# A change to a kernel

A Trainium2 kernel in raw Bass. Each change is traced through the code before it is run; then its result is given, and at the end why.

## The inputs

From the reference program:

~~~python
kernel_name = 'mk_adaln_ffn_d1_seqx_r4_e369a4'
~~~

The reference program's inputs, by name, type and shape:

~~~text
x: float32 [4, 512, 512]
itok_B_0_3: int32 [4]
L0_cond_W_base: float32 [512, 512]
L0_cond_Wt: float32 [512, 512]
L0_cond_A: float32 [4, 16, 512]
L0_cond_B_w: float32 [4, 512, 16]
L0_cond_Wp: float32 [512, 512]
L0_cond_scaling: float32 [4]
L0_ffn_gate_w: float32 [16, 512]
L0_ffn_w_gate: float32 [16, 352, 512]
L0_ffn_w_up: float32 [16, 352, 512]
L0_ffn_w_down: float32 [16, 512, 352]
~~~

## The kernel

This version passes the check below. Parts that the changes do not touch are left out, as marked.

~~~python
from contextlib import ExitStack, contextmanager, nullcontext
import concourse.bass as bass
from concourse import mybir
P = 128
F32 = mybir.dt.float32
F32R = mybir.dt.float32r
BF16 = mybir.dt.bfloat16
I32 = mybir.dt.int32
U32 = mybir.dt.uint32
ALU = mybir.AluOpType
ACT = mybir.ActivationFunctionType
AX_X = mybir.AxisListType.X
NBATCH, SEQ, H = 4, 512, 512
NADAPT, RANK = 4, 16
NEXP, INTER, TOPK = 16, 352, 2
NTOK = NBATCH * SEQ
KH = H // P
RR = NADAPT * RANK
CH = NTOK // P
CPB = CH // NBATCH
# ... lines 21 to 25 left out
TQ = 48
# ... lines 27 to 29 left out
EW = GUW + DW
PARTS = {"gu": (0, GUW), "dn": (GUW, DW)}
G2 = 2 * NEXP
Z2 = 2 * RANK
WG = Z2 + G2
WIDE = WG + 32
ZK = 3 * Z2
TABS = 5
# ... lines 38 to 46 stand in the diff
N_LEAD, N_COPY, N_SOON = 9, 5, 4
T_RETIRE = (NFULL + 3, NFULL + 9)
Q = 32
N_FREE = 3
N_EARLY, C_FLOOR, N_AHEAD = 2, 12, 5
C_SECOND, N_LATE = CH - 1, 3
ROW_GU, ROW_DN = 2816, 2048
W_NEW, W_SLOT = NEXP, 2 * NEXP
SKIP = 4096
C_ID, C_IQ, C_TOK, C_ADP, C_AT, C_BEF, C_TOP, C_RNK, C_SEL, C_SCL, C_GT, C_IDS, CW = (
# ... lines 57 to 63 stand in the diff
        arena0 = -(-nc.sbuf_base // 64) * 64
        arena_size = nc.sbuf_usable_end // 64 * 64 - arena0
        def region(start, size):
            at = [start]
            def place(name, shape, dt):
                nbytes = 2 if dt == BF16 else 4
                for s in shape[1:]:
                    nbytes *= s
                nbytes = -(-nbytes // 32) * 32
                assert at[0] + nbytes <= start + size, (name, at[0] + nbytes - start - size)
                t = nc.alloc_sbuf_tensor_at(name, shape, dt, offset=arena0 + at[0])
                at[0] += nbytes
                return t
            return place
        SLOT = EW * 4
        o_hi, o_lo, o_raw = 0, NSPLIT * SLOT, 2 * NSPLIT * SLOT
# ... lines 80 to 83 left out
        weights = region(0, o_b)
        w_hi = weights("w_hi", [P, NSPLIT * EW], F32R)
# ... lines 86 to 106 stand in the diff
        r_raw0 = region(o_raw, SLOT)
        rc = r_raw0("rc", [P, RW], F32)
        tri = r_raw0("tri", [P, P], BF16)
        ones = r_raw0("ones", [P, P], BF16)
        go_back = r_raw0("go_back", [P, NEXP, CH], BF16)
# ... lines 112 to 117 stand in the diff
        t2 = r_t("t2", [P, CH, NEXP], F32)
        sums = r_t("sums", [P, CH], F32)
        cc = [r_t(f"cc{i}", [P, CH], F32) for i in range(8)]
        slot_f, place_f, tile_f = [r_t(n, [P, NSEL], F32) for n in ("slot_f", "place_f", "tile_f")]
        slot_i, part_i = [r_t(n, [P, NSEL], I32) for n in ("slot_i", "part_i")]
        wd = r_t("wd", [P, 4, NEXP], F32)
# ... lines 124 to 141 stand in the diff
        r_y = region(o_b, KH * H * 4)
        r_e = region(o_b + KH * H * 4, 2 * KH * H * 4)
# ... lines 144 to 158 left out
        w_base_hi, w_base_lo = [r_w(n, [P, KH, H], F32R) for n in ("w_base_hi", "w_base_lo")]
        cs = r_c("cs", [P, CW], F32)
# ... lines 161 to 170 left out
        T_WORD, T_REX, NTAB = range(3)
        T_TILES, T_RUNS, T_NEED = NEXP, NEXP + 1, NEXP + 2
        toks = r_c("toks", [P, N_EARLY], F32)
        need = r_c("need", [1, N_EARLY], F32)
        tabs = r_c("tabs", [1, NTAB, TQ], I32)
        warm = region(o_b + B_SIZE - WARM * 2, WARM * 2)("warm", [P, WARM], BF16)
# ... lines 177 to 188 stand in the diff
        m_p, m_qt, m_q, m_qg, m_g, m_lt, m_lg, m_rk, m_tb = [
            sem("m_" + n) for n in ("p", "qt", "q", "qg", "g", "lt", "lg", "rk", "tb")]
        m_qs = sem("m_qs")
        m_y = sem("m_y")
        a_p, a_q, a_qt, a_ghi, a_lt, a_exp = [sem("a_" + n) for n in ("p", "q", "qt", "ghi", "lt", "exp")]
        a_xhi, v_xlo = sem("a_xhi"), sem("v_xlo")
        a_whi, v_wlo = sem("a_whi"), sem("v_wlo")
        a_z, v_z, a_qs = sem("a_z"), sem("v_z"), sem("a_qs")
        a_y = sem("a_y")
        v_mask, v_pick, v_qpick, v_qlo, v_q, v_mqg, v_gpad, v_glo = [
            sem("v_" + n) for n in ("mask", "pick", "qpick", "qlo", "q", "mqg", "gpad", "glo")]
        v_sh, v_cho, v_w12, v_ohq, v_ohm, v_tab, v_idx, v_w, v_gidx = [
            sem("v_" + n) for n in ("sh", "cho", "w12", "ohq", "ohm", "tab", "idx", "w", "gidx")]
        v_zero, v_per = sem("v_zero"), sem("v_per")
        d_fill = sem("d_fill")
        v_tok, m_need, v_need = sem("v_tok"), sem("m_need"), sem("v_need")
        p_warm = sem("p_warm")
        v_wd, m_wd = sem("v_wd"), sem("m_wd")
        v_chain = sem("v_chain")
        d_w = {part: sem(f"d_{part}") for part in PARTS}
        d_xs = [sem(f"d_xs{i}") for i in range(NXS)]
        v_xr = sem("v_xr")
        d_g = [sem(f"d_g{i}") for i in range(NXG)]
        d_s = [sem(f"d_s{i}") for i in range(NYS)]
        p_turn = sem("p_turn")
        a_gu, a_dn, v_gu, v_dn = sem("a_gu"), sem("a_dn"), sem("v_gu"), sem("v_dn")
# ... lines 215 to 220 stand in the diff
            if t < surely.get(eng.engine, NFULL):
                yield
# ... lines 223 to 249 left out
        def split_weights(e, count, t, word, part, own, first=0):
            gu = part == "gu"
            off, n = PARTS[part]
            act = own is a_gu or own is a_dn
# ... lines 254 to 260 stand in the diff
                split_part(e, act, (NRAW - 1) * EW + off + first, off + first, n - first, own)
                return
            run, new, src, dst = word
            fresh = new > 0 if t < surely.get(e.engine, NFULL) else new * W_SLOT * 2 + count > W_SLOT * 2 + t
# ... lines 265 to 274 left out
        def split_part(e, act, src, dst, n, own):
            raw, hi = w_raw[:, bass.ds(src, n)], w_hi[:, bass.ds(dst, n)]
            if act:
                e.activation(hi, raw, ACT.Copy).then_inc(own, 1)
            else:
                e.tensor_tensor(w_lo[:, bass.ds(dst, n)], raw, hi, ALU.subtract).then_inc(own, 1)
        @blk.sync
        def _(e):
            def load(dst, src, s):
                e.dma_start(dst, src).then_inc(s, 16)
            halves = [slice(i * KH // 2, (i + 1) * KH // 2) for i in range(2)]
# ... lines 286 to 305 stand in the diff
                if c < NBATCH:
                    rows = slice(c * SEQ, (c + 1) * SEQ)
                    e.dma_start(out[rows, :], x[rows, :]).then_inc(d_out[c], 16)
                if c == NBATCH:
                    rows = slice(C_FLOOR * P, NTOK)
                    e.dma_start(y_dram[rows, :], x[rows, :]).then_inc(d_fill, 16)
                if c == C_FLOOR:
                    e.wait_ge(d_fill, 16)
                e.wait_ge(a_y, c + 1)
                e.dma_start(y_dram[c * P:(c + 1) * P, :], y_st[c % NYST][:]).then_inc(d_y[c % NYST], 16)
# ... lines 316 to 359 left out
        def _(e):
            def k_sum(dst, pairs, first=True, last=True):
# ... lines 362 to 465 stand in the diff
                e.wait_ge(a_z, 2 * (b + 1))
# ... lines 467 to 483 stand in the diff
                    mm = e.transpose(bank[7][0:1, (2 + i) * P:(3 + i) * P], words_f[:, i:i + 1], ident)
                mm.then_inc(m_wd, 1)
            def need_turn():
                e.wait_ge(v_tok, 1)
                for i in range(N_EARLY):
                    mm = e.transpose(bank[7][0:1, i * P:(i + 1) * P], toks[:, i:i + 1], ident)
                mm.then_inc(m_need, 1)
            def slot_tables(dst, first, n):
                for j in range(NSEL):
                    mm = e.matmul(dst[:, 0:n * TQ], oh_m[:, j],
                                  oh_q[:, j, first:first + n].rearrange("p a n -> p (a n)"),
                                  start=j == 0, stop=j == NSEL - 1)
                mm.then_inc(m_tb, 1)
            def x_turn(e, count, t):
                with in_use(e, count, t):
                    e.wait_ge(d_g[t % NXG], 16 * (t // NXG + 1))
                    if t == 0:
                        e.wait_ge(a_y, CH - NYST + 1)
                    if t >= 1:
                        e.wait_ge(v_xt, t)
                    for k in range(KH):
# ... lines 505 to 522 stand in the diff
                        ranks()
                    if (c, k) == AT_TABLES:
# ... lines 525 to 536 left out
            def h_turn(t):
                with in_use(e, count, t):
# ... lines 539 to 543 left out
                    for k in range(KI):
                        w = P if k < KI - 1 else ILAST
                        mm = e.transpose(bank[1][0:w, k * P:(k + 1) * P], hh[t % 2][:, k * P:k * P + w], ident)
                    mm.then_inc(m_ht, 1)
            def gate_up(t):
                with in_use(e, count, t):
                    run, _, _, at = words[t]
                    if t == 0:
                        e.wait_ge(a_y, CH - 1)
                        e.wait_ge(v_idx, 1)
                    if t == 1:
                        e.wait_ge(a_y, CH)
# ... lines 556 to 559 left out
                    for k in range(KH):
# ... lines 561 to 564 left out
                        hi, lo = (v[t % 2][:, k * P:(k + 1) * P] for v in (xt_hi, xt_lo))
                        trio = ((hi, w_hi), (hi, w_lo), (lo, w_hi))
                        pairs = [(s, i) for i in range(3) for s in range(2)]
                        for s, i in sorted(pairs) if k == KH - 1 and gate_first(t) else pairs:
                            a, w = trio[i]
                            mm = e.matmul(bank[2 + 2 * s + t % 2][:, 0:INTER], a,
                                          w[:, bass.ds(at + (k * GU + s * INTER), INTER)],
                                          start=k == 0 and i == 0, stop=k == KH - 1 and i == 2)
                            if k == KH - 1 and (s, i) == (0, 2) and gate_first(t):
                                mm.then_inc(m_ga, 1)
                    mm.then_inc(m_gu, 1)
            def down(t):
                with in_use(e, count, t):
# ... lines 578 to 590 left out
                    for j, (k, i) in enumerate(order):
# ... lines 592 to 597 left out
                        mm = e.matmul(bank[6 + t % 2][:], a[t % 2][0:n, k * P:(k + 1) * P],
                                      w[0:n, bass.ds(at + (GUW + k * H), H)], start=j == 0, stop=j == 3 * KI - 1)
                    mm.then_inc(m_dn, 1)
# ... lines 601 to 621 left out
                    if t >= 2:
                        down(t - 1)
# ... lines 624 to 653 stand in the diff
                e.wait_ge(m_y, c + 1)
                if c >= NYST:
                    e.wait_ge(d_y[c % NYST], 16 * (c // NYST))
                e.activation(y_st[c % NYST][:], bank[c % 4][:], ACT.Copy).then_inc(a_y, 1)
            def x_evac(t):
                with in_use(e, count, t):
                    if t < N_PE:
                        e.wait_ge(m_xt, t + 1)
                    else:
                        e.wait_ge(v_xr, t - N_PE + 1)
# ... lines 664 to 683 stand in the diff
            y_stage(3)
            e.activation(first_silu[:], cs[:, C_ID:C_ID + 1], ACT.Silu)
            for c in range(4, CH):
                y_stage(c)
# ... lines 688 to 695 left out
            def h_evac(t):
                with in_use(e, count, t):
# ... lines 698 to 700 left out
                    e.activation(ht_hi[t % 2][:], bank[1][:, 0:KI * P], ACT.Copy).then_inc(a_ht, 1)
            def silu(t):
                with in_use(e, count, t):
# ... lines 704 to 707 left out
                    for i in range(NYST - 1) if t == 0 else ():
                        e.wait_ge(d_y[i], 16 * (CH // NYST))
# ... lines 710 to 712 left out
            def y_weighted(t):
                with in_use(e, count, t):
# ... lines 715 to 719 left out
                    e.activation(ys[t % NYS][:], bank[6 + t % 2][:], ACT.Copy, scale=wtab[:, t:t + 1]).then_inc(a_ys, 1)
# ... lines 721 to 760 left out
        def _(e):
            done = [0]
            def step(ins):
                done[0] += 1
                ins.then_inc(v_chain, 1)
                e.wait_ge(v_chain, done[0])
            def over_e(v):
                return v.unsqueeze(2).to_broadcast([P, CH, NEXP])
# ... lines 769 to 819 stand in the diff
            e.memset(go_back[:, :, 1:CH], 1.0).then_inc(v_chain, 1)
            e.memset(go_back[:, :, 0:1], 0.0).then_inc(v_chain, 1)
            done[0] += 4
            sh, ex, t1, oh1, oh2, sh2, rank = rt
            mx, r1, m2, r2, sm, e1, e2, den = cc
            rev = over_c(rc[:, R_REV:R_REV + NEXP])
# ... lines 826 to 832 stand in the diff
            step(e.scalar_tensor_tensor(t1[:], sh[:], 0.0, rev, ALU.is_ge, ALU.mult))
            step(e.tensor_reduce(r1[:], t1[:], AX_X, ALU.max))
            step(e.tensor_tensor(oh1[:], rev, over_e(r1[:]), ALU.is_equal))
            step(e.scalar_tensor_tensor(sh2[:], oh1[:], -3.0e38, sh[:], ALU.mult, ALU.add))
# ... lines 837 to 839 left out
            step(e.tensor_reduce(r2[:], t1[:], AX_X, ALU.max))
            step(e.tensor_tensor(oh2[:], rev, over_e(r2[:]), ALU.is_equal))
            e.tensor_tensor(chosen[:], oh1[:].rearrange("p c n -> p n c"), oh2[:].rearrange("p c n -> p n c"), ALU.add).then_inc(v_cho, 1)
# ... lines 843 to 848 stand in the diff
                step(e.tensor_reduce(sums[:], ex[:], AX_X, ALU.add))
                step(e.tensor_tensor(t2[:], ex[:], oh1[:], ALU.mult))
                step(e.tensor_reduce(w_top[0][:], t2[:], AX_X, ALU.add))
# ... lines 852 to 854 left out
            def token_weights():
# ... lines 856 to 860 left out
                e.tensor_tensor(w12[:, 0:CH], w1[:], w_one[:], ALU.mult).then_inc(v_chain, 1)
# ... lines 862 to 864 left out
                step(e.tensor_tensor(w_rest[0][:], w12[:], w_part[0][:], ALU.subtract))
                step(e.tensor_copy(w_part[1][:], w_rest[0][:]))
                step(e.tensor_tensor(w_rest[1][:], w_rest[0][:], w_part[1][:], ALU.subtract))
# ... lines 868 to 874 stand in the diff
            cum = rc[:, R_CUM:R_CUM + 256].rearrange("p (a n) -> p a n", n=NEXP)
            step(e.tensor_tensor(t1[:], ntile.unsqueeze(1).to_broadcast([P, NEXP, NEXP]), cum, ALU.mult))
            step(e.tensor_reduce(end, t1[:], AX_X, ALU.add))
# ... lines 878 to 882 left out
            at, prev, top = (cs[:, c:c + 1] for c in (C_AT, C_BEF, C_TOP))
            step(e.tensor_scalar(has, ntile, 0.0, None, ALU.is_gt))
            e.scalar_tensor_tensor(g2[:, 0], end, at, has, ALU.is_le, ALU.mult).then_inc(v_chain, 1)
            e.scalar_tensor_tensor(g2[:, 1], end, prev, has, ALU.is_le, ALU.mult).then_inc(v_chain, 1)
# ... lines 887 to 889 left out
            e.tensor_reduce(ce, t1[:], AX_X, ALU.add).then_inc(v_chain, 1)
# ... lines 891 to 896 left out
            e.tensor_reduce(of16, g2[:, 1], AX_X, ALU.add).then_inc(v_chain, 1)
# ... lines 898 to 927 left out
            def weigh(i):
                e.tensor_tensor(oh_q[:, :, 2 + i], where, wide(w_part[i][:]), ALU.mult).then_inc(v_chain, 1)
# ... lines 930 to 936 left out
            for k in range(TOPK):
                ks = slice(k * CH, (k + 1) * CH)
# ... lines 939 to 1043 left out
        def _(e):
# ... lines 1045 to 1059 left out
            def scatter(t):
                with in_use(e, count, t):
                    late = range(max(t - N_FREE + 1, 0), t)
                    done = {u: 16 * (u // NYS + 1) for u in late}
                    if t >= NYS + N_FREE:
                        first = table(e, T_WORD, t, 0, W_SLOT * NSPLIT - 1) & W_NEW
# ... lines 1066 to 1076 left out
            for t in range(N_EARLY):
                top = table(e, T_REX, T_NEED + t, C_FLOOR * P - 1, NTOK - 1) & (NTOK - 1)
# ... lines 1079 to 1101 left out
def kernel(**inputs):
# ... lines 1103 to 1105 left out
    get = {k: np.asarray(v) for k, v in inputs.items()}
    def chunks(a):
        return a.reshape(KH, P, -1).transpose(1, 0, 2)
    cst = np.zeros((P, CW), np.float32)
# ... lines 1110 to 1116 left out
    low, rank = np.arange(P) // RR, np.arange(P) % RANK
    cst[:, C_RNK:C_RNK + RANK] = rank[:, None] == np.arange(RANK)
    cst[:, C_SEL:C_SEL + ZK] = (rank[:, None] == np.arange(ZK) % RANK) & (low[:, None] == np.arange(ZK) // (2 * Z2))
    rcst = np.zeros((P, RW), np.float32)
# ... lines 1121 to 1128 left out
    xin = x.reshape(NBATCH, SEQ, KH, P).transpose(0, 3, 2, 1)
# ... lines 1130 to 1133 left out
    cst[:, C_SCL] = np.tile(np.repeat(get["L0_cond_scaling"], RANK), P // RR)
    cst[:, C_GT:C_GT + KH * NEXP] = gt.reshape(P, -1)
    wt, wpt = chunks(get["L0_cond_Wt"]), chunks(get["L0_cond_Wp"].T)
    head, head2 = [np.concatenate([a.reshape(P, -1), w[:, :KH // 2].reshape(P, -1)], axis=1) for a, w in ((at, wt), (bw, wpt))]
# ... lines 1138 to 1140 left out
    dn = np.zeros((NEXP, KI * P, H), np.float32)
    dn[:, :INTER] = get["L0_ffn_w_down"].transpose(0, 2, 1)
    dn = dn.reshape(NEXP, KI, P, H).transpose(0, 2, 1, 3).reshape(NEXP, P, DW)
# ... lines 1144 to 1150 stand in the diff
    nc = bacc.Bacc("TRN2", target_bir_lowering=False, num_devices=1)
    aps = {k: nc.dram_tensor(k, v.shape, mybir.dt.from_np(v.dtype), kind="ExternalInput").ap() for k, v in arrays.items()}
    out = nc.dram_tensor("out", (NTOK, H), F32, kind="ExternalOutput").ap()
    build(nc, out=out, **aps)
    r = run_bass_kernel_spmd(nc, [arrays], core_ids=[0])
    return r.results[0]["out"].reshape(NBATCH, SEQ, H)
~~~

## The check

Each version is built for the chip and then run in the instruction-level simulator with its race detector on. The run must end, and the outputs must be finite and agree with the reference within bounds. A version can fail by a data race, a semaphore race, a deadlock, NaN or inf, wrong values, a read of memory that it has not written, or a refusal by the build. The simulator fills memory that was never written with NaN and refuses most reads of bytes that still belong to an earlier tile.

## Change 1, to the kernel above

~~~diff
--- before.py
+++ after.py
@@ -38,9 +38,9 @@
 NRAW, NSPLIT = 2, 3
 HEAD = KH * RR + KH // 2 * H
 WARM = 256
-N_WARM0 = 20
+N_WARM0 = 16
 C_WORDS, C_LOAD, C_SPLIT = 8, 7, 10
-AT_TURN, AT_RANKS, AT_TABLES, AT_NEED, AT_X = (3, 3), (6, 0), (12, 1), (12, 3), (CH - 1, 2)
+AT_TURN, AT_RANKS, AT_TABLES, AT_NEED, AT_X = (4, 0), (6, 1), (12, 1), (12, 3), (CH - 1, 2)
 NYST = 4
 NXG, NYS = 8, 4
 N_PE, NXS = 7, 4
@@ -57,7 +57,7 @@
     0, P, P + TQ, *(P + TQ + CH + i for i in range(5)),
     *(P + TQ + CH + 4 + RANK + i for i in (0, P, P + 1, P + 1 + KH * NEXP, P + 1 + KH * NEXP + NBATCH)))
 R_TRI, R_ONE, R_REV, R_THR, R_CUM, R_TH3, R_IM, RW = 0, P, 2 * P, 2 * P + 16, 2 * P + 32, 2 * P + 288, 2 * P + 293, 3 * P + 293
-def build(nc, cst, rcst, head, head2, wt, wpt, wb, wbt, xin, x, wall, out):
+def build(nc, cst, rcst, lead, head, head2, wt, wpt, wb, xin, x, wall, out):
     with ExitStack() as ctx:
         def sem(name):
             return ctx.enter_context(nc.semaphore(name))
@@ -86,21 +86,21 @@
         w_lo = weights("w_lo", [P, NSPLIT * EW], F32R)
         w_raw = weights("w_raw", [P, NRAW * EW], F32)
         r_hi0 = region(o_hi, SLOT)
-        x_st = [r_hi0(f"x_st{i}", [P, KH, SEQ], F32) for i in range(2)]
+        lead_sb = r_hi0("lead_sb", [P, KH, 2, SEQ], F32)
         r_hi12 = region(o_hi + SLOT, 2 * SLOT)
         x_hi = r_hi12("x_hi", [P, NBATCH, KH, SEQ], F32R)
         oh_m = region(o_hi + SLOT, KH * SEQ * 4)("oh_m", [P, NSEL, P], BF16)
         r_raw1 = region(o_raw + SLOT, SLOT)
+        x_st2 = r_raw1("x_st2", [P, KH, SEQ], F32)
         head_sb = r_raw1("head_sb", [P, HEAD], F32)
         wt_sb = r_raw1("wt_sb", [P, KH // 2, H], F32)
-        head2_sb = r_raw1("head2_sb", [P, HEAD], F32)
+        x_st3 = region(o_raw + SLOT + KH * SEQ * 4, KH * SEQ * 4)("x_st3", [P, KH, SEQ], F32)
         r_lo0 = region(o_lo, SLOT)
         wpt_sb = r_lo0("wpt_sb", [P, KH // 2, H], F32)
-        at_s = head_sb[:, 0:KH * RR].rearrange("p (k r) -> p k r", r=RR)
-        bw_in = head2_sb[:, 0:KH * RR].rearrange("p (k r) -> p k r", r=RR)
-        bw_s = r_lo0("bw_s", [P, KH, P], F32)
         gt_s = r_lo0("gt_s", [P, KH, NBATCH, NEXP], F32)
         wb_sb = r_lo0("wb_sb", [P, KH, H], F32)
+        q_sum = r_lo0("q_sum", [RR, H], F32)
+        fold = r_lo0("fold", [P, RR], F32)
         r_lo12 = region(o_lo + SLOT, 2 * SLOT)
         x_lo = r_lo12("x_lo", [P, NBATCH, KH, SEQ], F32R)
         oh_q = region(o_lo + SLOT, 2 * KH * SEQ * 4)("oh_q", [P, NSEL, TABS, TQ], BF16)
@@ -112,6 +112,8 @@
         r_g = region(o_raw + 4096, SLOT - 4096)
         g_sb = r_g("g_sb", [P, KH, (NBATCH + 1) * 2, 2, NEXP], F32R)
         lt_sb = r_g("lt_sb", [NBATCH * G2, SEQ], F32)
+        head2_sb = r_g("head2_sb", [P, HEAD], F32)
+        at_s, bw_s = [v[:, 0:KH * RR].rearrange("p (k r) -> p k r", r=RR) for v in (head_sb, head2_sb)]
         r_t = region(o_raw + 4096, SLOT - 4096)
         rt = [r_t(f"rt{i}", [P, CH, NEXP], F32) for i in range(7)]
         chosen, so_far = [r_t(n, [P, NEXP, CH], BF16) for n in ("chosen", "so_far")]
@@ -124,18 +126,17 @@
         wc = [r_t(f"wc{i}", [P, 1], F32) for i in range(4)]
         rr = r_t("rr", [P, 2], F32)
         words_f = r_t("words_f", [P, 2], F32)
-        r_x = region(o_raw + SLOT, SLOT)
-        x_st += [r_x(f"x_st{i}", [P, KH, SEQ], F32) for i in (2, 3)]
         r_b = region(o_b, B_SIZE - WARM * 2)
-        wbt_sb = r_b("wbt_sb", [P, KH, H], F32)
+        x_st1 = r_b("x_st1", [P, KH, SEQ], F32)
+        wbt_v, x_st = lead_sb[:, :, 0], [lead_sb[:, :, 1], x_st1[:], x_st2[:], x_st3[:]]
         q_stack = r_b("q_stack", [P, NBATCH, H], F32R)
         z_stack = r_b("z_stack", [P, NBATCH, SEQ], F32R)
         q_st = r_b("q_st", [P, H], F32R)
-        qt_sb = r_b("qt_sb", [RR, H], F32)
-        p_sb = r_b("p_sb", [RR, H], F32)
+        qt_sb = r_b("qt_sb", [P, H], F32)
+        p_sb = r_b("p_sb", [P, H], F32)
         q_sb = r_b("q_sb", [P, KH, RR], F32)
         q_pick = r_b("q_pick", [P, NBATCH, P], F32R)
-        pick = r_b("pick", [RR, NBATCH, 2, RANK], F32)
+        pick = r_b("pick", [P, NBATCH, 2, RANK], F32)
         mask, scaled = [r_b(n, [P, NBATCH], F32) for n in ("mask", "scaled")]
         r_y = region(o_b, KH * H * 4)
         y_st = [r_y(f"y_st{i}", [P, H], F32) for i in range(NYST)]
@@ -177,12 +178,14 @@
         first_silu = r_c("first_silu", [P, 1], F32)
         ident = cs[:, C_ID:C_ID + P]
         bank = [ctx.enter_context(nc.psum_tensor(f"bank{i}", [P, 512], F32)) for i in range(8)]
-        qs_bank = [bank[i] for i in (6, 7, 5, 3)]
+        qs_bank = [bank[i] for i in (4, 6, 4, 6)]
+        lg_bank = [bank[i] for i in (6, 7, 4, 5)]
         g_ps = bank[4][:].rearrange("p (k b n) -> p k b n", k=KH, n=NEXP)
         y_dram = nc.dram_tensor("y_rows", [NTOK, H], F32, kind="Internal").ap()
         d_cst, d_rc = sem("d_cst"), sem("d_rc")
-        v_bw, v_gt = sem("v_bw"), sem("v_gt")
-        d_wt, d_wpt, d_wb, d_wbt = [[sem(f"d_{n}{i}") for i in range(2)] for n in ("wt", "wpt", "wb", "wbt")]
+        v_fold, v_gt, v_qsum, v_xhi = sem("v_fold"), sem("v_gt"), sem("v_qsum"), sem("v_xhi")
+        d_lead = [sem(f"d_lead{k}") for k in range(KH)]
+        d_wt, d_wpt, d_wb = [[sem(f"d_{n}{i}") for i in range(2)] for n in ("wt", "wpt", "wb")]
         d_x = [[sem(f"d_x{b}_{i}") for i in range(2)] for b in range(NBATCH)]
         d_out = [sem(f"d_out{b}") for b in range(NBATCH)]
         d_y = [sem(f"d_y{i}") for i in range(NYST)]
@@ -215,6 +218,9 @@
         m_xt, m_ga, m_gu, m_ht, m_dn = [sem("m_" + n) for n in ("xt", "ga", "gu", "ht", "dn")]
         a_xt, v_xt, a_sg, v_h, a_ht, v_ht, a_ys = [
             sem(n) for n in ("a_xt", "v_xt", "a_sg", "v_h", "a_ht", "v_ht", "a_ys")]
+        def x_halves(b, i):
+            return KH * (b > 0) + 2 * max(b - 1, 0) + i
+        X_ALL = x_halves(NBATCH, 0)
         blk = ctx.enter_context(nc.Block())
         @contextmanager
         def in_use(eng, count, t):
@@ -254,7 +260,7 @@
             if t == 0:
                 if act:
                     e.wait_ge(d_w[part], 16)
-                    e.wait_ge(v_xlo, 2 * NBATCH)
+                    e.wait_ge(v_xlo, X_ALL)
                 else:
                     e.wait_ge(a_gu if gu else a_dn, 1)
                     e.wait_ge(m_g, 1)
@@ -286,20 +292,18 @@
             def load_x(b):
                 for i, half in enumerate(halves):
                     load(x_st[b][:, half], xin[b][:, half], d_x[b][i])
-            load(head_sb[:], head, d_wt[0])
-            load(wt_sb[:], wt, d_wt[1])
+            for k in range(KH):
+                load(lead_sb[:, k], lead[:, k], d_lead[k])
             load(head2_sb[:], head2, d_wpt[0])
             load(wpt_sb[:], wpt, d_wpt[1])
             load(cs[:], cst, d_cst)
-            for i, half in enumerate(halves):
-                load(wb_sb[:, half], wb[:, half], d_wb[i])
-            for i, half in enumerate(halves):
-                load(wbt_sb[:, half], wbt[:, half], d_wbt[i])
-            load_x(0)
+            load(head_sb[:], head, d_wt[0])
+            load(wb_sb[:, halves[0]], wb[:, halves[0]], d_wb[0])
+            load(wt_sb[:], wt, d_wt[1])
+            load(wb_sb[:, halves[1]], wb[:, halves[1]], d_wb[1])
             load_x(1)
-            e.wait_ge(m_p, 1)
             load_x(2)
-            e.wait_ge(m_qt, 1)
+            e.wait_ge(m_p, 2)
             load_x(3)
             load(rc[:], rcst, d_rc)
             for c in range(CH):
@@ -362,104 +366,97 @@
                 for i, (a, b) in enumerate(pairs):
                     mm = e.matmul(dst, a, b, start=first and i == 0, stop=last and i == len(pairs) - 1)
                 return mm
-            def low_rank(dst, a, top, big, landed):
-                rows = [top[:, KH * RR + k * H:KH * RR + (k + 1) * H] for k in range(KH // 2)]
-                rows += [big[:, k] for k in range(KH // 2)]
-                for k in range(KH):
-                    if k % (KH // 2) == 0:
-                        e.wait_ge(landed[k // (KH // 2)], 16)
-                    mm = k_sum(dst, [(a[:, k], rows[k])], first=k == 0, last=k == KH - 1)
-                return mm
+            def low_rank(dst, a, top, big, landed, k, first, last):
+                e.wait_ge(landed[k // (KH // 2)], 16)
+                rows = top[:, KH * RR + k * H:KH * RR + (k + 1) * H] if k < KH // 2 else big[:, k - KH // 2]
+                return k_sum(dst, [(a[:, k], rows)], first=first, last=last)
+            def b_pair(k):
+                for half in range(2):
+                    mm = low_rank(bank[6][half * RR:(half + 1) * RR, :], bw_s, head2_sb, wpt_sb, d_wpt, k + 2 * half, k == 0, k == 1)
+                    if k == 1:
+                        mm.then_inc(m_qt, 1)
+            def a_gate_pair(k):
+                mm = low_rank(bank[5][0:RR, :], at_s, head_sb, wt_sb, d_wt, k, k == 0, k == KH - 1)
+                if k == KH - 1:
+                    mm.then_inc(m_p, 1)
+                e.wait_ge(d_wb[k // (KH // 2)], 16)
+                mm = k_sum(bank[5][RR:P, :], [(gt_s[:, k], wb_sb[:, k])], first=k == 0, last=k == KH - 1)
+                if k == KH - 1:
+                    mm.then_inc(m_p, 1)
             def keep_warm(n):
                 for _ in range(n):
                     e.matmul(bank[7][:, 0:WARM], warm[:, 0:P], warm[:], start=True, stop=True)
             e.wait_ge(p_warm, 1)
             keep_warm(N_WARM0)
-            low_rank(bank[0][0:RR, :], at_s, head_sb, wt_sb, d_wt).then_inc(m_p, 1)
-            e.wait_ge(v_bw, 1)
-            low_rank(bank[1][:], bw_s, head2_sb, wpt_sb, d_wpt).then_inc(m_qt, 1)
-            g_dst = [bank[4][:, h * P:(h + 1) * P] for h in range(KH)]
-            def gate_rows(i):
-                e.wait_ge(d_wb[i], 16)
-                for h in range(KH):
-                    for k in range(i * KH // 2, (i + 1) * KH // 2):
-                        e.matmul(g_dst[h].rearrange("p (b a n) -> p b a n", a=2, n=NEXP)[:, :, 1], wb_sb[:, k, h * P:(h + 1) * P],
-                                 gt_s[:, k], start=h == k == 0, stop=False, skip_group_check=True)
-            e.wait_ge(v_gt, 1)
-            gate_rows(0)
-            e.wait_ge(d_cst, 16)
-            e.wait_ge(a_qt, 1)
-            for k in range(KH):
-                mm = e.transpose(bank[2][:, k * RR:(k + 1) * RR], qt_sb[:, k * P:(k + 1) * P], ident[0:RR, 0:RR])
-            mm.then_inc(m_q, 1)
-            gate_rows(1)
-            e.wait_ge(v_q, 1)
-            k_sum(bank[3][0:RR, 0:NEXP], [(q_sb[:, k], gt_s[:, k, 0]) for k in range(KH)]).then_inc(m_qg, 1)
+            def y_first(k, chunks):
+                def add(c, x, w):
+                    e.matmul(bank[c][:], x[:, 0, k, c * P:(c + 1) * P], w[:, k],
+                             start=k == 0 and x is x_hi and w is w_base_hi, stop=False, skip_group_check=True)
+                e.wait_ge(a_whi, k + 1)
+                if k == 0:
+                    e.wait_ge(v_xhi, 1)
+                else:
+                    e.wait_ge(a_xhi, k)
+                for c in chunks:
+                    add(c, x_hi, w_base_hi)
+                e.wait_ge(v_wlo, k + 1)
+                for c in chunks:
+                    add(c, x_hi, w_base_lo)
+                e.wait_ge(v_xlo, k + 1)
+                for c in chunks:
+                    add(c, x_lo, w_base_hi)
+            def q_turn():
+                e.wait_ge(a_qt, 1)
+                e.wait_ge(v_fold, 1)
+                for k in range(KH):
+                    mm = e.matmul(bank[7][:, k * RR:(k + 1) * RR], qt_sb[:, k * P:(k + 1) * P], fold[:], start=True, stop=True)
+                mm.then_inc(m_q, 1)
+            def gate_b():
+                e.wait_ge(v_q, 1)
+                k_sum(bank[7][0:RR, KH * RR:KH * RR + NEXP], [(q_sb[:, k], gt_s[:, k, 0]) for k in range(KH)]).then_inc(m_qg, 1)
             def pick_rows(b):
                 e.wait_ge(v_qpick, b + 1)
                 if b == 0:
                     e.wait_ge(v_qlo, 1)
-                if b == 3:
-                    e.wait_ge(v_mqg, 1)
+                if b >= 2:
+                    e.wait_ge(a_qs, b - 1)
                 e.matmul(qs_bank[b][:], q_pick[:, b], q_st[:], start=True, stop=True).then_inc(m_qs, 1)
-            for b in range(NBATCH - 1):
-                pick_rows(b)
-            e.wait_ge(a_p, 1)
-            e.wait_ge(v_pick, 1)
-            e.wait_ge(v_mqg, 1)
-            for h in range(KH):
-                mm = e.matmul(g_dst[h], p_sb[:, h * P:(h + 1) * P], pick[:].rearrange("p b a n -> p (b a n)"),
-                              start=False, stop=True, skip_group_check=True)
-            mm.then_inc(m_g, 1)
-            pick_rows(3)
+            def gate_matrix():
+                e.wait_ge(a_p, 1)
+                e.wait_ge(v_pick, 3)
+                e.wait_ge(v_mqg, 1)
+                e.wait_ge(a_qs, 3)
+                for h in range(KH):
+                    mm = e.matmul(bank[4][:, h * P:(h + 1) * P], p_sb[:, h * P:(h + 1) * P],
+                                  pick[:].rearrange("p b a n -> p (b a n)"), start=True, stop=True)
+                mm.then_inc(m_g, 1)
             def logits(b):
                 if b == 0:
-                    e.wait_ge(v_gpad, 1)
+                    e.wait_ge(v_gpad, 2)
                     e.wait_ge(v_glo, 1)
-                    e.wait_ge(a_qs, 2)
-                if b >= 2:
-                    e.wait_ge(a_lt, b - 1)
-                    e.wait_ge(a_z, 2 * (b - 2) + 1)
-                    e.wait_ge(v_z, b - 1)
-                e.wait_ge(v_xlo, 2 * (b + 1))
+                    e.wait_ge(a_qs, NBATCH)
                 g = [g_sb[:, k].rearrange("p b h n -> p (b h n)")[:, b * WG:b * WG + WIDE] for k in range(KH)]
-                k_sum(bank[6 + b % 2][0:WIDE, :], [(g[k], x[:, b, k]) for k in range(KH) for x in (x_hi, x_lo)]
-                      ).then_inc(m_lt, 1)
+                for i in range(2):
+                    e.wait_ge(v_xlo, x_halves(b, i + 1) if b else KH)
+                    mm = k_sum(lg_bank[b][0:WIDE, :], [(g[k], x[:, b, k]) for k in (2 * i, 2 * i + 1) for x in (x_hi, x_lo)],
+                               first=i == 0, last=i == 1)
+                mm.then_inc(m_lt, 1)
             def logits_turn():
                 e.wait_ge(a_lt, NBATCH)
-                e.wait_ge(a_qs, 3)
+                e.wait_ge(a_z, 1)
+                e.wait_ge(v_z, 1)
                 for r in range(CPB):
-                    mm = e.transpose(bank[5][:, r * P:(r + 1) * P], lt_sb[:, r * P:(r + 1) * P], ident)
+                    mm = e.transpose(bank[6][:, r * P:(r + 1) * P], lt_sb[:, r * P:(r + 1) * P], ident)
                 mm.then_inc(m_lg, 1)
-            def y_base(c, ks=range(KH)):
+            def y_base(c, ks):
                 b, r = divmod(c, CPB)
-                if c == 2:
-                    e.wait_ge(v_q, 1)
-                if c == 3:
-                    e.wait_ge(a_qs, NBATCH)
-                if c >= 4:
-                    e.wait_ge(a_y, c - 3)
-                dst = bank[c % 4][:]
-                def high(k):
-                    hi = x_hi[:, b, k, r * P:(r + 1) * P]
-                    e.matmul(dst, hi, w_base_hi[:, k], start=k == 0, stop=False, skip_group_check=True)
-                    e.matmul(dst, hi, w_base_lo[:, k], start=False, stop=False, skip_group_check=True)
-                def low(k):
-                    e.matmul(dst, x_lo[:, b, k, r * P:(r + 1) * P], w_base_hi[:, k], start=False, stop=False, skip_group_check=True)
+                e.wait_ge(a_y, c - 3)
                 for k in ks:
-                    if c > 0:
-                        e.wait_ge(v_wlo, k // 2 + 1)
-                        e.wait_ge(v_xlo, 2 * b + k // 2 + 1)
-                        high(k)
-                        low(k)
-                    elif k % 2 == 0:
-                        e.wait_ge(a_xhi, k // 2 + 1)
-                        e.wait_ge(v_wlo, k // 2 + 1)
-                        high(k)
-                        high(k + 1)
-                        e.wait_ge(v_xlo, k // 2 + 1)
-                        low(k)
-                        low(k + 1)
+                    hi, lo = (v[:, b, k, r * P:(r + 1) * P] for v in (x_hi, x_lo))
+                    e.wait_ge(v_xlo, x_halves(b, k // 2 + 1))
+                    e.matmul(bank[c % 4][:], hi, w_base_hi[:, k], start=k == 0, stop=False, skip_group_check=True)
+                    e.matmul(bank[c % 4][:], hi, w_base_lo[:, k], start=False, stop=False, skip_group_check=True)
+                    e.matmul(bank[c % 4][:], lo, w_base_hi[:, k], start=False, stop=False, skip_group_check=True)
             def y_rank(c):
                 b, r = divmod(c, CPB)
                 e.wait_ge(a_qs, NBATCH)
@@ -467,17 +464,12 @@
                 e.wait_ge(v_z, b + 1)
                 e.matmul(bank[c % 4][:], z_stack[0:ZK, b, r * P:(r + 1) * P], q_stack[0:ZK, b],
                          start=False, stop=True, skip_group_check=True).then_inc(m_y, 1)
-            def y_chunk(c):
-                y_base(c)
-                y_rank(c)
             def ranks():
-                e.wait_ge(a_z, 2 * NBATCH - 3)
-                e.wait_ge(v_z, NBATCH - 1)
                 e.wait_ge(v_cho, 1)
                 e.matmul(bank[6][:, 0:CH * NEXP], tri[:], chosen[:].rearrange("p n c -> p (n c)"), start=True, stop=False)
                 e.wait_ge(v_per, 1)
                 e.matmul(bank[6][:, 0:CH * NEXP], ones[:], so_far[:].rearrange("p n c -> p (n c)"), start=False, stop=True)
-                e.matmul(bank[5][:, 0:NEXP], ones[:], so_far[:, :, CH - 1], start=True, stop=True).then_inc(m_rk, 1)
+                e.matmul(bank[6][:, CH * NEXP:(CH + 1) * NEXP], ones[:], so_far[:, :, CH - 1], start=True, stop=True).then_inc(m_rk, 1)
             def words_turn():
                 e.wait_ge(v_wd, 1)
                 for i in range(2):
@@ -505,18 +497,32 @@
                         rows = xg[t % NXG][:].rearrange("p (r k) -> p k r", k=KH)[:, k]
                         mm = e.transpose(bank[0][:, k * P:(k + 1) * P], rows, ident)
                     mm.then_inc(m_xt, 1)
-            y_base(0)
-            logits(0)
-            y_base(1)
-            logits(1)
-            y_rank(0)
-            y_rank(1)
-            y_chunk(2)
-            logits(2)
-            y_base(3, [0])
-            logits(3)
-            for c in range(3, CH):
-                for k in range(c == 3, KH):
+            y_first(0, range(NYST))
+            y_first(1, range(NYST))
+            y_first(2, (0, 1))
+            b_pair(0)
+            b_pair(1)
+            y_first(2, (2, 3))
+            q_turn()
+            e.wait_ge(v_gt, 1)
+            a_gate_pair(0)
+            a_gate_pair(1)
+            pick_rows(0)
+            pick_rows(1)
+            gate_b()
+            pick_rows(2)
+            a_gate_pair(2)
+            pick_rows(3)
+            a_gate_pair(3)
+            y_first(3, (0, 1))
+            gate_matrix()
+            y_first(3, (2, 3))
+            for b in range(NBATCH):
+                logits(b)
+            for c in range(NYST):
+                y_rank(c)
+            for c in range(NYST, CH):
+                for k in range(KH):
                     if (c, k) == AT_TURN:
                         logits_turn()
                     if (c, k) == AT_RANKS:
@@ -624,30 +630,28 @@
         @blk.scalar
         def _(e):
             halves = [slice(i * KH // 2, (i + 1) * KH // 2) for i in range(2)]
-            e.wait_ge(m_p, 1)
-            e.activation(p_sb[:], bank[0][0:RR, :], ACT.Copy).then_inc(a_p, 1)
-            e.wait_ge(m_qt, 1)
-            e.activation(qt_sb[:], bank[1][0:RR, :], ACT.Copy).then_inc(a_qt, 1)
+            for k in range(KH):
+                e.wait_ge(d_lead[k], 16)
+                e.activation(w_base_hi[:, k], wbt_v[:, k], ACT.Copy).then_inc(a_whi, 1)
+                if k > 0:
+                    e.activation(x_hi[:, 0, k], x_st[0][:, k], ACT.Copy).then_inc(a_xhi, 1)
+            e.wait_ge(m_qt, 2)
+            e.activation(qt_sb[:], bank[6][:], ACT.Copy).then_inc(a_qt, 1)
+            e.activation(q_sum[:], bank[6][RR:P, :], ACT.Copy).then_inc(a_q, 1)
             e.wait_ge(d_cst, 16)
-            e.activation(q_st[:], bank[1][:], ACT.Copy, scale=cs[:, C_SCL:C_SCL + 1]).then_inc(a_q, 1)
-            for i, half in enumerate(halves):
-                e.wait_ge(d_wbt[i], 16)
-                e.activation(w_base_hi[:, half], wbt_sb[:, half], ACT.Copy).then_inc(a_whi, 1)
-            def x_split(b):
-                for i, half in enumerate(halves):
-                    e.wait_ge(d_x[b][i], 16)
-                    e.activation(x_hi[:, b, half], x_st[b][:, half], ACT.Copy).then_inc(a_xhi, 1)
+            e.wait_ge(v_qsum, 1)
+            e.activation(q_st[0:RR], q_sum[:], ACT.Copy, scale=cs[0:RR, C_SCL:C_SCL + 1]).then_inc(a_q, 1)
+            def x_split(b, i):
+                e.wait_ge(d_x[b][i], 16)
+                e.activation(x_hi[:, b, halves[i]], x_st[b][:, halves[i]], ACT.Copy).then_inc(a_xhi, 1)
             def q_out(b):
                 e.wait_ge(m_qs, b + 1)
                 e.activation(q_stack[0:ZK, b], qs_bank[b][0:ZK], ACT.Copy).then_inc(a_qs, 1)
             def logits_out(b):
-                lg = bank[6 + b % 2]
                 e.wait_ge(m_lt, b + 1)
-                if b < 2:
-                    e.activation(z_stack[0:Z2, b], lg[0:Z2], ACT.Copy).then_inc(a_z, 1)
-                e.activation(lt_sb[b * G2:(b + 1) * G2], lg[Z2:WG], ACT.Copy).then_inc(a_lt, 1)
-                if b >= 2:
-                    e.activation(z_stack[0:Z2, b], lg[0:Z2], ACT.Copy).then_inc(a_z, 1)
+                e.activation(lt_sb[b * G2:(b + 1) * G2], lg_bank[b][Z2:WG], ACT.Copy).then_inc(a_lt, 1)
+            def z_out(b):
+                e.activation(z_stack[0:Z2, b], lg_bank[b][0:Z2], ACT.Copy).then_inc(a_z, 1)
                 e.wait_ge(a_z, 2 * b + 1)
                 e.activation(z_stack[2 * Z2:ZK, b], z_stack[0:Z2, b], ACT.Copy).then_inc(a_z, 1)
             def y_stage(c):
@@ -664,20 +668,27 @@
                     if t >= 2:
                         e.wait_ge(m_gu, t - 1)
                     e.activation(xt_hi[t % 2][:], x_rows(t), ACT.Copy).then_inc(a_xt, 1)
-            x_split(0)
+            for b in range(3):
+                q_out(b)
+            x_split(1, 0)
+            q_out(3)
+            e.wait_ge(m_p, 2)
+            e.activation(p_sb[:], bank[5][:], ACT.Copy).then_inc(a_p, 1)
+            x_split(1, 1)
             e.wait_ge(m_g, 1)
             e.activation(g_sb[:, :, 0:2 * NBATCH, 0], g_ps, ACT.Copy).then_inc(a_ghi, 1)
-            for b in range(NBATCH):
-                q_out(b)
-            x_split(1)
-            logits_out(0)
-            x_split(2)
-            logits_out(1)
-            x_split(3)
-            for c in range(2):
-                y_stage(c)
+            for b in (2, 3):
+                for i in range(2):
+                    x_split(b, i)
+            for b in range(2):
+                logits_out(b)
+                z_out(b)
             logits_out(2)
             logits_out(3)
+            y_stage(0)
+            y_stage(1)
+            z_out(2)
+            z_out(3)
             y_stage(2)
             e.wait_ge(v_sh, 1)
             e.activation(rt[1][:], rt[0][:], ACT.Exp).then_inc(a_exp, 1)
@@ -769,51 +780,61 @@
             def over_c(v):
                 return v.unsqueeze(1).to_broadcast([P, CH, NEXP])
             halves = [slice(i * KH // 2, (i + 1) * KH // 2) for i in range(2)]
-            e.wait_ge(d_wpt[0], 16)
-            e.tensor_copy(bw_s[:].rearrange("p k (i r) -> p k i r", i=P // RR),
-                          bw_in.unsqueeze(2).to_broadcast([P, KH, P // RR, RR])).then_inc(v_bw, 1)
+            for k in range(KH):
+                if k == 0:
+                    e.wait_ge(d_lead[0], 16)
+                    e.tensor_copy(x_hi[:, 0, 0], x_st[0][:, 0]).then_inc(v_xhi, 1)
+                e.wait_ge(a_whi, k + 1)
+                e.tensor_tensor(w_base_lo[:, k], wbt_v[:, k], w_base_hi[:, k], ALU.subtract).then_inc(v_wlo, 1)
+                if k == 0:
+                    e.wait_ge(v_xhi, 1)
+                else:
+                    e.wait_ge(a_xhi, k)
+                e.tensor_tensor(x_lo[:, 0, k], x_st[0][:, k], x_hi[:, 0, k], ALU.subtract).then_inc(v_xlo, 1)
             e.wait_ge(d_cst, 16)
+            e.tensor_tensor(fold[:], ident[:, 0:RR], ident[:, RR:P], ALU.add).then_inc(v_fold, 1)
             gt_in = cs[:, C_GT:C_GT + KH * NEXP].rearrange("p (k n) -> p k n", n=NEXP)
             e.tensor_copy(gt_s[:], gt_in.unsqueeze(2).to_broadcast([P, KH, NBATCH, NEXP])).then_inc(v_gt, 1)
             step(e.tensor_copy(mask[:], cs[:, C_IDS:C_IDS + NBATCH].bitcast(I32)))
             step(e.tensor_scalar(mask[:], mask[:], cs[:, C_ADP:C_ADP + 1], None, ALU.is_equal))
             e.tensor_scalar(scaled[:], mask[:], cs[:, C_SCL:C_SCL + 1], None, ALU.mult).then_inc(v_mask, 1)
-            e.tensor_tensor(pick[:, :, 0], mask[0:RR].unsqueeze(2).to_broadcast([RR, NBATCH, RANK]),
+            e.memset(pick[RR:P, :, 0], 0.0).then_inc(v_pick, 1)
+            e.tensor_copy(pick[RR:P, :, 1], cs[RR:P, C_ID + RR:C_ID + P].rearrange("p (b n) -> p b n", n=NEXP)).then_inc(v_pick, 1)
+            e.tensor_tensor(pick[0:RR, :, 0], mask[0:RR].unsqueeze(2).to_broadcast([RR, NBATCH, RANK]),
                             cs[0:RR, C_RNK:C_RNK + RANK].unsqueeze(1).to_broadcast([RR, NBATCH, RANK]),
                             ALU.mult).then_inc(v_pick, 1)
             for b in range(NBATCH):
                 e.tensor_scalar(q_pick[:, b], cs[:, C_SEL:C_SEL + P], mask[:, b:b + 1], None, ALU.mult).then_inc(v_qpick, 1)
-            def x_low(b):
-                for i, half in enumerate(halves):
-                    e.wait_ge(a_xhi, 2 * b + i + 1)
-                    e.tensor_tensor(x_lo[:, b, half], x_st[b][:, half], x_hi[:, b, half], ALU.subtract).then_inc(v_xlo, 1)
+            def x_low(b, i):
+                half = halves[i]
+                e.wait_ge(a_xhi, x_halves(b, i))
+                e.tensor_tensor(x_lo[:, b, half], x_st[b][:, half], x_hi[:, b, half], ALU.subtract).then_inc(v_xlo, 1)
             def z_low(b):
-                lg = bank[6 + b % 2]
+                lg = lg_bank[b]
                 e.wait_ge(a_z, 2 * b + 1)
                 e.tensor_tensor(z_stack[Z2:2 * Z2, b], lg[0:Z2], z_stack[0:Z2, b], ALU.subtract).then_inc(v_z, 1)
             e.wait_ge(a_q, 1)
-            e.scalar_tensor_tensor(q_st[RR:P], bank[1][RR:P], cs[RR:P, C_SCL:C_SCL + 1], q_st[RR:P], ALU.mult, ALU.subtract).then_inc(v_qlo, 1)
+            e.tensor_tensor(q_sum[:], bank[6][0:RR, :], q_sum[:], ALU.add).then_inc(v_qsum, 1)
             e.wait_ge(m_q, 1)
-            e.tensor_copy(q_sb[:].rearrange("p k r -> p (k r)"), bank[2][:, 0:KH * RR]).then_inc(v_q, 1)
-            e.wait_ge(a_whi, 1)
-            e.tensor_tensor(w_base_lo[:, halves[0]], wbt_sb[:, halves[0]], w_base_hi[:, halves[0]], ALU.subtract).then_inc(v_wlo, 1)
+            e.tensor_copy(q_sb[:].rearrange("p k r -> p (k r)"), bank[7][:, 0:KH * RR]).then_inc(v_q, 1)
+            e.wait_ge(v_qsum, 1)
+            e.wait_ge(a_q, 2)
+            e.scalar_tensor_tensor(q_st[RR:P], q_sum[:], cs[0:RR, C_SCL:C_SCL + 1], q_st[0:RR], ALU.mult, ALU.subtract).then_inc(v_qlo, 1)
             e.wait_ge(m_qg, 1)
             e.wait_ge(v_mask, 1)
-            e.tensor_tensor(pick[:, :, 1], bank[3][0:RR, 0:NEXP].unsqueeze(1).to_broadcast([RR, NBATCH, NEXP]),
+            e.tensor_tensor(pick[0:RR, :, 1], bank[7][0:RR, KH * RR:KH * RR + NEXP].unsqueeze(1).to_broadcast([RR, NBATCH, NEXP]),
                             scaled[0:RR].unsqueeze(2).to_broadcast([RR, NBATCH, NEXP]), ALU.mult).then_inc(v_mqg, 1)
-            e.wait_ge(a_whi, 2)
-            e.tensor_tensor(w_base_lo[:, halves[1]], wbt_sb[:, halves[1]], w_base_hi[:, halves[1]], ALU.subtract).then_inc(v_wlo, 1)
-            x_low(0)
+            x_low(1, 0)
             e.wait_ge(a_ghi, 1)
             e.tensor_copy(g_sb[:, :, 2 * NBATCH, 0], g_ps[:, :, 0]).then_inc(v_gpad, 1)
             e.tensor_copy(g_sb[:, :, 2 * NBATCH, 1], g_ps[:, :, 0]).then_inc(v_gpad, 1)
             e.tensor_tensor(g_sb[:, :, 0:2 * NBATCH, 1], g_ps, g_sb[:, :, 0:2 * NBATCH, 0], ALU.subtract).then_inc(v_glo, 1)
-            x_low(1)
+            x_low(1, 1)
+            for b in (2, 3):
+                for i in range(2):
+                    x_low(b, i)
             z_low(0)
-            x_low(2)
             z_low(1)
-            x_low(3)
-            z_low(2)
             e.wait_ge(d_rc, 16)
             e.tensor_copy(tri[:], rc[:, R_TRI:R_TRI + P]).then_inc(v_chain, 1)
             e.tensor_copy(ones[:], rc[:, R_ONE:R_ONE + P]).then_inc(v_chain, 1)
@@ -826,7 +847,7 @@
             e.wait_ge(m_lg, 1)
             lg = sh2[:]
             step(e.tensor_reduce(lg.rearrange("p (b r) n -> p b r n", b=NBATCH),
-                                 bank[5][:].rearrange("p (r b h n) -> p b r n h", r=CPB, b=NBATCH, h=2), AX_X, ALU.add))
+                                 bank[6][:].rearrange("p (r b h n) -> p b r n h", r=CPB, b=NBATCH, h=2), AX_X, ALU.add))
             step(e.tensor_reduce(mx[:], lg, AX_X, ALU.max))
             e.tensor_tensor(sh[:], lg, over_e(mx[:]), ALU.subtract).then_inc(v_sh, 1)
             e.wait_ge(v_sh, 1)
@@ -843,6 +864,7 @@
             e.wait_ge(v_cho, 1)
             e.tensor_tensor_scan(so_far[:].rearrange("p n c -> p (n c)"), go_back[:].rearrange("p n c -> p (n c)"),
                                  chosen[:].rearrange("p n c -> p (n c)"), 0.0, ALU.mult, ALU.add).then_inc(v_per, 1)
+            z_low(2)
             z_low(3)
             def softmax_sums():
                 e.wait_ge(a_exp, 1)
@@ -868,7 +890,7 @@
                 e.tensor_copy(w_part[2][:], w_rest[1][:]).then_inc(v_w12, 1)
             e.wait_ge(m_rk, 1)
             cnt, ntile, end, off = (v[:, 0:NEXP] for v in (sm, e1, e2, den))
-            step(e.tensor_copy(cnt, bank[5][:, 0:NEXP]))
+            step(e.tensor_copy(cnt, bank[6][:, CH * NEXP:(CH + 1) * NEXP]))
             thr = rc[:, R_THR:R_THR + 16].unsqueeze(1).to_broadcast([P, NEXP, 16])
             step(e.tensor_tensor(t1[:], cnt.unsqueeze(2).to_broadcast([P, NEXP, 16]), thr, ALU.is_gt))
             step(e.tensor_reduce(ntile, t1[:], AX_X, ALU.add))
@@ -1144,7 +1166,8 @@
     arrays = {
         "cst": cst, "rcst": rcst, "head": head, "head2": head2,
         "wt": wt[:, KH // 2:], "wpt": wpt[:, KH // 2:],
-        "wb": chunks(get["L0_cond_W_base"]), "wbt": chunks(get["L0_cond_W_base"].T),
+        "wb": chunks(get["L0_cond_W_base"]),
+        "lead": np.stack([chunks(get["L0_cond_W_base"].T), xin[0]], axis=2),
         "xin": xin, "x": x.reshape(NTOK, H), "wall": np.concatenate([gu, dn], axis=2),
     }
     arrays = {k: np.ascontiguousarray(v) for k, v in arrays.items()}
~~~

### Trace

1. Hunks in order.
 - Constants: `N_WARM0` 16, `AT_TURN` (4,0), `AT_RANKS` (6,1).
 - Signature and arrays: `lead` replaces `wbt`; `xin[0]` travels inside it.
 - SBUF: `lead_sb`, `x_st1`, `x_st2`, `x_st3`, `head2_sb`, `q_sum`, `fold` placed; `qt_sb`, `p_sb`, `pick` grow to 128 partitions.
 - PSUM: `qs_bank` 4,6,4,6; `lg_bank` 6,7,4,5; chunks 0 to 3 stay open in banks 0 to 3.
 - Semaphores: `d_lead`, `v_fold`, `v_qsum`, `v_xhi`; the counting rule `x_halves`.
 - Sync, PE, ACT and DVE programs reordered around these; count column of `ranks` moved to bank 6.

2. Space. GUW is 2816 and DW 1536, so SLOT is 17408 bytes. `lead_sb` is 4·2·512·4 = 16384 and fits. `r_raw1` holds 8192 + 5120 + 4096 = 17408, exactly full. `r_lo0` holds 4096 + 1024 + 8192 + 2048 + 256 = 15616. `r_g` holds 5120 + 2048 + 5120 = 12288 of 13312. In `r_b`, `x_st1` takes the 8192 bytes of `wbt_sb`, and the widened tiles cost no more per partition. No assert fires.

3. Does `x_st3` overwrite `head_sb` and `wt_sb` too soon? It covers bytes 8192 to 16384 of that slot. `load_x(3)` follows `e.wait_ge(m_p, 2)`. Both `m_p` increments sit on k = 3 matmuls, one after the last `at_s` product and one after the gate product. The Trainium skill's TensorE page says matmuls complete in program order, so every earlier reader is finished.

4. Other overlays. `y_st` lies over `x_st1`. `y_stage(0)` needs `m_y` 1, from `y_rank(0)`, which PE issues after `logits(3)`; that waited for `v_xlo` 10, so both readers of `x_st1` are through. `rt` covers `g_sb` and `lt_sb` and is written after `m_lg`; `chosen` and later tiles over `head2_sb` come later still, after `b_pair`. In `w_lo` slot 0, the DVE split waits `m_g` 1: PE has then used `wpt_sb`, `gt_s`, `wb_sb`, `fold`; `q_sum` was read by ACT under `a_q` 2, which DVE waited for. `oh_q` lies over `x_lo` of batch 1, which chunks 6 and 7 still read; the writer's lines are left out, and the turn moves only one k later.

5. Counts of x. ACT increments `a_xhi` for k = 1,2,3 of batch 0 (3), then per half: (1,0) gives 4, (1,1) gives 5, (2,0) gives 6, (3,1) gives 9. `x_low(b, i)` waits `x_halves`: 4, 5, 6, and 9 for (3,1). Each matches the half read. `v_xlo` reaches 4 after batch 0, 5 after (1,0), 10 at the end; `X_ALL` = 4 + 6 = 10. `y_base` for b = 1, k = 0 waits 5, for k = 2 waits 6. `y_first(0)` waits `v_xhi`; `y_first(3)` waits `a_xhi` 3, `a_whi` 4, `v_wlo` 4, `v_xlo` 4. All exact.

6. `b_pair`: for k = 0 the halves write bank 6 partitions 0–63 and 64–127 with start; for k = 1 they add and stop, each giving `m_qt`. Rows are chunks 0,1 and 2,3; `landed[0]` also covers `bw_s`. Do the two open groups clear each other's bits? The PSUM page makes the clear cover a bank times the written quadrants, and these are quadrants 0–1 and 2–3. The same answer holds for `a_gate_pair` in bank 5, whose two halves stay open across other groups.

7. Values. `fold` is two identity halves added, so `q_turn` yields the sum of both partial products, [128,64] per k. ACT copies the upper half into `q_sum`; DVE adds bank 6's lower half after `a_q` 1; ACT writes the high part after `v_qsum`; DVE writes the low part after `a_q` 2. The scale column is tiled every RR rows, so `cs[0:RR]` serves rows 64 up. SBUF inputs start at partition 0, so the VectorE quadrant hang does not arise. `pick` rows 64 up are zero for a = 0 and identity over (b n) for a = 1, which routes the gate rows of `p_sb` to the columns the removed `gate_rows` added. `v_pick` 3 plus `v_mqg` covers every part.

8. Is `gt_s[:, k]` legal as stationary operand? It is [128,4,16], 64 contiguous values into 64 output partitions. It is now three-dimensional on that side; no printed check rejects this, and the Trainium skill does not say that the stationary side must be flat. Some doubt remains with the builder.

9. Banks before the logits. Bank 7: warmups, `q_turn`, DVE copy, then `gate_b` behind `v_q`; its product is read before `v_mqg`, which precedes `logits(1)`. Bank 6: all reads of the qt sums precede `v_qlo`, and `pick_rows(0)` waits for it before bank 6 is written by `pick_rows(1)`. `pick_rows(2)` and (3) wait `a_qs` 1 and 2. `gate_matrix` waits `a_qs` 3 before reusing bank 4, and `a_p` frees bank 5. ACT and DVE reads of `g_ps` are separated by `a_ghi`; `logits(0)` waits `v_gpad` 2 and `v_glo`.

10. After the logits. `logits_turn` rewrites bank 6 behind `a_lt` 4, `a_z` 1, `v_z` 1, which close all readers of logits 0. `ranks` lost its z waits, but bank 6 now held batch 0, and `v_cho` follows DVE's reduction of that bank. The count matmul's start clears bits, not data, in columns 0–255, and that group has stopped. ACT's `z_out` for 2 and 3 precedes DVE's `z_low`, by `a_z` 5 and 7, in banks 4 and 5. A table matmul reusing those banks needs DVE tables made after `z_low(3)`; its destination is left out.

11. Can the queues lock? PE reaches `pick_rows(0)` needing `v_qlo`, which needs `m_q` (already issued) and ACT's `q_st`. ACT's `x_split(1, 0)` needs only loads issued before the `m_p` wait. DVE needs `m_qg` after `pick_rows(1)`, which does not await DVE beyond `v_qpick`. `y_rank(0)` needs `a_z` 2, placed before `y_stage(0)`. `y_rank(8)` needs `v_z` 3; DVE gets there after `m_lg` at (4,0), with no later PE dependency. Every wait has its increment.

12. Removed waits: PE's own `d_cst` wait is gone, yet `ident` is read after `v_fold`, posted by DVE after `d_cst`. `d_wbt` and `v_bw` have no waiter left in printed lines. DVE's k > 0 reads of `lead_sb` follow `a_whi`, posted after ACT waited on that k's `d_lead`.

13. Weighing: no certain fault appears. The residual doubts are the stationary shape in step 8 and the unseen lines. The riskiest new access is the load of `x_st3` over live weights, closed by `e.wait_ge(m_p, 2)`. The forecast is a pass.

Verdict before the run: it passes the check (chance of passing: 82 in 100).

### Result

The version passed the check.

## Why change 1 passed

A near version failed with a data race:

~~~text
RaceCondition: Single-core race (core 0)
READ(gt_s_60) without proper synchronization with prior op WRITE(gt_s_60) which is DVE instruction #11, but this READ is only synchronized with DVE instructions through #10.
Prior Instruction I-15343 : DVE TensorCopy out=[dt.float32@gt_s_60_set:[[256, 128], [1, 256]]] in=[dt.float32@cs_150_set+341:[[409, 128], [16, 4], [0, 4], [1, 16]]]  update:S[v_gt]++1
[cut]
~~~

From that version to this one:

~~~diff
--- before.py
+++ after.py
@@ -505,4 +505,5 @@
             y_first(2, (2, 3))
             q_turn()
+            e.wait_ge(v_gt, 1)
             a_gate_pair(0)
             a_gate_pair(1)
~~~

A likely place to break is the move of the `gt_s` products to a new position on PE. `gt_s` is copied on DVE right after `fold`, and `a_gate_pair(0)` is its first reader.

On DVE the first loop gives 9 instructions (one `x_hi` copy, four `w_base_lo`, four `x_lo`). `fold` is #10 and the `gt_s` copy, which posts `v_gt`, is #11. The wait in `q_turn`, `e.wait_ge(v_fold, 1)`, therefore covers DVE only through #10. The earlier wait inside `y_first`, up to `v_xlo` 3 by then, covers less.

The near version lacks `e.wait_ge(v_gt, 1)` between `q_turn()` and `a_gate_pair(0)`. Its message matches: a READ of `gt_s_60` "only synchronized with DVE instructions through #10", against write #11. The part shown, which is cut, does not print the reading instruction; that is likely the gate product in `a_gate_pair(0)`. The waits on `d_wt` and `d_wb` there concern loads, not DVE.

With the wait restored, every `gt_s` read in `a_gate_pair` and `gate_b` follows it on PE. The rule comes from the message and code: a semaphore posted by one DVE instruction does not cover the next one.

On a chip. No chip run of this version is shown, and a pass in the simulator leaves that open.

The trace in hindsight. The forecast was right, but the trace never tested the deciding wait. Step 8 asks only whether `gt_s[:, k]` is a legal operand, step 4 only when its bytes are freed, and step 12 lists removed waits without following `v_gt` to its new place. The run settles step 8: the build accepted the three-dimensional stationary operand. It also found no fault behind the doors of steps 4 and 10, which rested on left-out lines (the `oh_q` writer, the table destination). The closing words of step 11, that every wait has its increment, also reach past the printed lines. The `x_st3` overlay that step 13 names is closed by `e.wait_ge(m_p, 2)`; no run of a version without it is shown.

To carry over. When a change moves matmuls to a new place in PE's program, find for each operand that DVE writes the DVE instruction that writes it, and check that a wait on PE before the first read reaches that very instruction, not the one issued just before it.
